# A change to a kernel

A Trainium2 kernel in raw Bass. Each change is traced through the code before it is run; then its result is given, and at the end why.

## The inputs

From the reference program:

~~~python
kernel_name = 'mk_xattn_ffn_d4_seqx_r8_a664a6'
~~~

The reference program's inputs, by name, type and shape:

~~~text
x: float32 [8, 128, 128]
ctx_1024: float32 [8, 128, 128]
mask_Bx1xSxS2_bk0: bool [8, 1, 128, 128]
L0_xattn_Wq: float32 [128, 128]
L0_xattn_Wk: float32 [128, 128]
L0_xattn_Wv: float32 [128, 128]
L0_xattn_Wo: float32 [128, 128]
L0_ffn_Ws: float32 [128, 8]
L0_ffn_bs: float32 [8]
L0_ffn_W1: float32 [8, 128, 512]
L0_ffn_b1: float32 [8, 512]
L0_ffn_W2: float32 [8, 512, 128]
L0_ffn_b2: float32 [8, 128]
L1_xattn_W_q: float32 [128, 128]
L1_xattn_W_k: float32 [128, 128]
L1_xattn_W_v: float32 [128, 128]
L1_xattn_W_proj: float32 [128, 128]
L1_xattn_b_proj: float32 [128]
L1_ffn_w_gate: float32 [384, 128]
L1_ffn_w_up: float32 [384, 128]
L1_ffn_w_down: float32 [128, 384]
L2_xattn_Wq: float32 [128, 128]
L2_xattn_bq: float32 [128]
L2_xattn_Wkv: float32 [128, 256]
L2_xattn_bkv: float32 [256]
L2_xattn_Wo: float32 [128, 128]
L2_xattn_bo: float32 [128]
L2_ffn_centroids: float32 [8, 128]
L2_ffn_ln_g: float32 [8, 128]
L2_ffn_ln_b: float32 [8, 128]
L2_ffn_W1: float32 [8, 128, 512]
L2_ffn_b1: float32 [8, 512]
L2_ffn_W2: float32 [8, 512, 128]
L2_ffn_b2: float32 [8, 128]
L3_xattn_Wq: float32 [16, 128, 8]
L3_xattn_bq: float32 [16, 8]
L3_xattn_Wk: float32 [16, 128, 8]
L3_xattn_bk: float32 [16, 8]
L3_xattn_Wv: float32 [16, 128, 8]
L3_xattn_bv: float32 [16, 8]
L3_xattn_Wo: float32 [128, 128]
L3_xattn_bo: float32 [128]
L3_ffn_routers: float32 [4, 128, 16]
L3_ffn_W1: float32 [16, 128, 512]
L3_ffn_W2: float32 [16, 512, 128]
~~~

## The kernel

This version passes the check below. Parts that the changes do not touch are left out, as marked.

~~~python
import concourse.bass as bass
from concourse import mybir
from contextlib import ExitStack
F32 = mybir.dt.float32
BF16 = mybir.dt.bfloat16
I32 = mybir.dt.int32
U32 = mybir.dt.uint32
U8 = mybir.dt.uint8
ALU = mybir.AluOpType
ACT = mybir.ActivationFunctionType
AX = mybir.AxisListType
P = 128
B = 8
D = 128
# ... lines 15 to 18 left out
F = 512
FC = F // P
QF = 384
QC = QF // P
E8, E16 = 8, 16
SB = 64
NG = 16
XG = 8
GS = E16 * SB // P
NG8 = 12
ORDER = [g for n in range(GS) for g in (n, GS + n)]
ORDER8 = [g for n in range(E8 * SB // P) for g in (n, GS + n)] + list(range(GS + E8 * SB // P, 2 * GS))
# ... lines 31 to 54 left out
        self.before, self.par = before, par
# ... lines 56 to 64 left out
def build(nc, a, out):
    ctx = ExitStack()
    with ctx:
        def sb(name, shape, dt=F32):
            return ctx.enter_context(nc.sbuf_tensor(name, shape, dt))
        sems = {}
        def S(name):
            if name not in sems:
                sems[name] = ctx.enter_context(nc.semaphore(name))
            return sems[name]
        def due(n):
            return not (isinstance(n, int) and n <= 0)
        x = sb("x", [P, B, D])
        xn = sb("xn", [P, B, D])
# ... lines 79 to 85 left out
        o_sb = sb("o_sb", [P, D])
        oT = sb("oT", [P, P])
        scr = sb("scr", [P, 3 * QC * B * P])
        PT = [scr[:, 0:2048].rearrange("p (c n) -> p c n", c=2), scr[:, 6144:8192].rearrange("p (c n) -> p c n", c=2)]
        QT = scr[:, 2048:4096].rearrange("p (c b q) -> p c b q", c=2, b=B)
        Km = scr[:, 4096:6144].rearrange("p (u c v k) -> p u c v k", u=2, c=2, v=HV)
        work = scr[0:E8, 4096:5120]
        brow = scr[0:2 * 8, 4096:4096 + P].rearrange("p (h r) -> p h r", h=HC)
        craw = scr[:, 0:B * D].rearrange("p (b d) -> p b d", b=B)
        fill = sb("fill", [P, B, P], BF16)
        mask8 = sb("mask8", [P, B, P], U8)
        wq = sb("wq", [P, 4, H, ROWS])
        wk = sb("wk", [P, 4, H, ROWS])
        wv = sb("wv", [P, 4, D])
        wo = sb("wo", [P, 4, D])
        bcol = sb("bcol", [P, 8, 2])
        bv = sb("bv", [P, 2, D])
        bo = sb("bo", [P, 3, D])
        ident = sb("ident", [P, P])
        identb = sb("identb", [P, P], BF16)
        tri = sb("tri", [P, P], BF16)
        ones = sb("ones", [P, P])
        onesb = sb("onesb", [P, P], BF16)
        hmask = sb("hmask", [P, HC])
        hmask4 = sb("hmask4", [P, HV])
        ind = sb("ind", [P, 2, 2, HC * P], BF16)
        half = sb("half", [P, B])
        spare = sb("spare", [P, 1])
        stats = sb("stats", [P, B, 6])
        mv = sb("mv", [P, B, 2])
        rstd = sb("rstd", [P, B])
        big = sb("big", [P, 4 * E8 * F])
        wraw = big[:, 2 * E8 * F:2 * E8 * F + 1280].rearrange("p (n d) -> p n d", n=10)
        wqr = big[:, 2 * E8 * F + 1280:2 * E8 * F + 2432].rearrange("p (n k) -> p n k", n=3)
        W1 = {0: big[:, 0:E8 * F], 2: big[:, 2 * E8 * F:3 * E8 * F], 3: big[:, 0:E16 * F]}
# ... lines 121 to 128 stand in the diff
        b8 = sb("b8", [E8, F])
        e8w = sb("e8w", [E8, 3, D])
        rw = sb("rw", [P, 2, E8])
        rw16 = sb("rw16", [P, NT, E16])
        bs8 = sb("bs8", [P, E8])
        lg = sb("lg", [P, B * E16])
        lt = sb("lt", [P, B * E16])
        ohb = sb("ohb", [P, B * E16], BF16)
        r1 = sb("r1", [P, B])
        wtop = sb("wtop", [P, B])
        erev = sb("erev", [P, E16])
        c1 = sb("c1", [P, E16])
        c2 = sb("c2", [P, E16])
        ci = sb("ci", [P, E16], I32)
        slotf = sb("slotf", [P, B])
        slot = sb("slot", [P, B], I32)
        jrow = sb("jrow", [1, NG])
        iot = scr[:, 8448:8448 + P].bitcast(I32)
        iotp = sb("iotp", [P, 1], I32)
        lanes = sb("lanes", [P, P], BF16)
        row = sb("row", [P, 1])
        tiles = sb("tiles", [P, B])
        rowi = sb("rowi", [P, NG], I32)
        groups = sb("groups", [P, NG], BF16)
        far = sb("far", [P, E16])
        blank = sb("blank", [P, 2, NG], BF16)
        jcmp = scr[0:1, 7040:7040 + NG * E16].rearrange("p (j e) -> p j e", j=NG)
        bef = sb("bef", [1, NG])
        be = sb("be", [1, NG], I32)
        lane = sb("lane", [P, B])
        group = sb("group", [P, B])
        tok2 = sb("tok2", [P, B, 2], BF16)
        w3 = sb("w3", [P, B, 3], BF16)
# ... lines 162 to 164 left out
        xs = sb("xs", [P, 2, D])
        xsT = sb("xsT", [P, 2, P])
        hb = sb("hb", [P, F])
        oU = hb
        hs = sb("hs", [P, F])
        hT = sb("hT", [P, F])
        ys = sb("ys", [P, 2, D])
# ... lines 172 to 181 left out
        b1z = hT[:, 0:FC * E8 * (2 * E8 - 1)].rearrange("p (c e z) -> p c e z", c=FC, e=E8)
        KTf = KT[:, :, :, :].rearrange("p c b k -> p (c b k)")
        W1d = [KTf[:, 0:2 * F], KTf[:, 2 * F:4 * F], scr[:, 7296:7296 + 2 * F]]
# ... lines 185 to 194 left out
        xn_d = nc.dram_tensor("xn_d", (B * P + P, D), F32, kind="Internal").ap()
        ya_d = nc.dram_tensor("ya_d", (B * P + NG * P, D), F32, kind="Internal").ap()
        yb_d = nc.dram_tensor("yb_d", (B * P + NG * P, D), F32, kind="Internal").ap()
# ... lines 198 to 210 left out
        bank = [psum[:, n, :] for n in range(8)]
# ... lines 212 to 226 left out
        def pool_attention(pool, L):
            n0 = B * L
            def masked_keys(i):
                for c in range(2):
                    if i >= 2:
                        pool.wait_ge(S(f"weights_ps{c}"), n0 + i - 1)
                    pool.tensor_tensor(Km[:, i % 2, c, :, :], KT[:, c, i, :].unsqueeze(1).to_broadcast([P, HV, P]),
                                       hmask4[:, :].unsqueeze(2).to_broadcast([P, HV, P]), ALU.mult
# ... lines 235 to 238 left out
        def act_xnT(act, m):
            for n in range(2):
                act.wait_ge(S("xnT_ps"), 2 * m + n + 1)
                act.activation(xnT[:, 512 * n:512 * n + 512], bank[n], ACT.Copy).then_inc(S("xnT_copied"), 1)
        def act_attention(act, L):
# ... lines 244 to 250 left out
            def exp(i, c):
# ... lines 252 to 254 left out
                act.activation(PT[i % 2][:, c, :], pair(weights_unit(i, c)), ACT.Exp, scale=SCALE
                               ).then_inc(S(f"exp{c}"), 1)
            def copy_oU(i):
# ... lines 258 to 260 left out
                act.activation(oU[:, :], bank[6], ACT.Copy).then_inc(S("oU_copied"), 1)
            def copy_oT(i):
                act.wait_ge(S("oT_ps"), n0 + i + 1)
                act.activation(oT[:, :], bank[7][:, 0:P], ACT.Copy).then_inc(S("oT_copied"), 1)
# ... lines 265 to 291 left out
        def dve_attention(dve, link, L):
# ... lines 293 to 317 left out
            def normalise(i):
                dve.wait_ge(S("avs_ps"), n0 + i + 1)
                link(dve, dve.reciprocal(rs[:, :].unsqueeze(2), avs[:, :, DH:DH + 1]))
                dve.tensor_tensor(o_sb[:, :].rearrange("p (h d) -> p h d", h=H), avs[:, :, 0:DH],
                                  rs[:, :].unsqueeze(2).to_broadcast([P, H, DH]), ALU.mult
# ... lines 323 to 369 left out
        def pe_attention(pe, L):
# ... lines 371 to 377 left out
            if L == 2:
                pe.wait_ge(S("x_quantised"), 2)
                pe.wait_ge(S("b2_folded"), 1)
# ... lines 381 to 387 left out
            def scores(i, c):
# ... lines 389 to 398 left out
                if L == 1:
                    for r in range(2):
                        ins = pe.matmul(bank[u + r].rearrange("p (j k) -> p j k", j=4), identb[:, :],
                                        fill[:, i, :].unsqueeze(1).to_broadcast([P, 4, P]),
# ... lines 403 to 419 left out
            def weights(i, c):
# ... lines 421 to 434 left out
                for r in range(2):
# ... lines 436 to 440 left out
                    if L == 1:
                        ins = pe.matmul(bank[u + r].rearrange("p (j k) -> p j k", j=4), fill[:, i, :],
                                        identb[:, :].unsqueeze(1).to_broadcast([P, 4, P]),
# ... lines 444 to 528 left out
        def pe_blocks(pe, m):
            n0 = m.before
            w1, w2 = W1[m.layer], W2[m.layer]
            def tokens(j, p):
                pe.wait_ge(S(f"gathered{p}"), m.stored(j, p) + 16)
                if due(n0 + j):
                    pe.wait_ge(S("xsT_copied"), n0 + j)
                pe.transpose(bank[0][:, 0:P], xs[:, p, :], ident[:, :]).then_inc(S("xsT_ps"), 1)
            def hidden(j, p):
                e = expert(pe, m, j)
                pe.wait_ge(S("xsT_copied"), n0 + j + 1)
                pe.matmul(bank[1], xsT[:, p, :], w1[:, bass.ds(e * F, F)], start=True, stop=True
                          ).then_inc(S("h_ps"), 1)
            def transposes(j):
# ... lines 543 to 545 left out
                for c in range(FC):
# ... lines 547 to 554 left out
            def outputs(j, p):
# ... lines 556 to 559 left out
                for c in range(FC):
                    ins = pe.matmul(bank[3][:, 0:D], hT[:, P * c:P * c + P], w2[:, bass.ds(e * F + P * c, D)],
                                    start=c == 0, stop=c == FC - 1)
# ... lines 563 to 586 left out
        def dve_blocks(dve, link, m):
# ... lines 588 to 593 left out
            def copy_xsT(j, p):
# ... lines 595 to 597 left out
                dve.tensor_copy(xsT[:, p, :], bank[0][:, 0:P]).then_inc(S("xsT_copied"), 1)
# ... lines 599 to 605 left out
            def outputs(j, p):
# ... lines 607 to 613 left out
                dve.tensor_tensor(ys[:, p, :], bank[3][:, 0:D], bias, ALU.add).then_inc(S("y_ready"), 1)
# ... lines 615 to 631 left out
        def pe_counts(pe, k, E):
            pe.wait_ge(S("onehot"), k.route + 1)
            pe.matmul(bank[5][:, 0:B * E], tri[:, :], ohb[:, 0:B * E], start=True, stop=False)
            for b in range(B - 1):
                n = B - 1 - b
                pe.matmul(bank[5][:, E * b + E:B * E].rearrange("p (b e) -> p b e", b=n), onesb[:, :],
                          ohb[:, E * b:E * b + E].unsqueeze(1).to_broadcast([P, n, E]),
# ... lines 639 to 643 left out
        def dve_softmax(dve, link, k, E, bias=None):
# ... lines 645 to 648 left out
            else:
                link(dve, dve.tensor_tensor(v(lg), v(bank[4]), bias.unsqueeze(1).to_broadcast([P, B, E]), ALU.add))
            link(dve, dve.tensor_reduce(r1[:, :].unsqueeze(2), v(lg), AX.X, ALU.max))
            dve.tensor_tensor(v(lg), v(lg), r1[:, :].unsqueeze(2).to_broadcast([P, B, E]), ALU.subtract
                              ).then_inc(S("logits_shifted"), 1)
            dve.wait_ge(S("logits_exp"), k.exps + 1)
            link(dve, dve.tensor_reduce(r1[:, :].unsqueeze(2), v(lt), AX.X, ALU.add))
            link(dve, dve.reciprocal(r1[:, :], r1[:, :]))
            return dve.tensor_tensor(v(lt), v(lt), r1[:, :].unsqueeze(2).to_broadcast([P, B, E]), ALU.mult)
# ... lines 658 to 713 left out
        def dve_quantised_weights(dve, link):
            v = wqr[:, :, :].rearrange("p n (k i) -> p (n k) i", i=32)
            wide = lambda t: t[:, :].unsqueeze(2).to_broadcast([P, 36, 32])
            flat = wqr[:, :, :].rearrange("p n k -> p (n k)")
            dve.wait_ge(S("ld_wqr"), 48)
            link(dve, dve.tensor_reduce(wsc[:, :].unsqueeze(2), v, AX.X, ALU.max, apply_absolute_value=True))
            link(dve, dve.tensor_scalar(wsc[:, :], wsc[:, :], 1.0 / WMAX, TINY, ALU.mult, ALU.max))
            link(dve, dve.reciprocal(wrc[:, :], wsc[:, :]))
            link(dve, dve.tensor_tensor(v, v, wide(wrc), ALU.mult))
            link(dve, dve.tensor_scalar(flat, flat, WMAX, -WMAX - 1.0, ALU.min, ALU.max))
            link(dve, dve.tensor_scalar(flat, flat, MAGIC, MAGIC, ALU.add, ALU.subtract))
            dve.tensor_tensor(v, v, wide(wsc), ALU.mult).then_inc(S("wq4"), 1)
        def pe_later_weights(pe):
            pe.wait_ge(S("ld_wt"), 64)
            for n in range(4):
                ins = pe.transpose(bank[2][:, P * n:P * n + P], wraw[:, 6 + n, :], ident[:, :])
            ins.then_inc(S("wt_ps"), 1)
            pe.wait_ge(S("ld_e8w"), 48)
            for n in range(3):
                ins = pe.transpose(bank[3][:, E8 * n:E8 * n + E8], e8w[:, n, :], ident[0:E8, 0:E8])
            ins.then_inc(S("e8w_ps"), 1)
            pe.wait_ge(S("wq4"), 1)
            pe.wait_ge(S("xnT_copied"), 4)
            for n in range(3):
                for t in range(QC):
                    ins = pe.transpose(bank[[0, 1, 5][n]][:, P * t:P * t + P], wqr[:, n, P * t:P * t + P], ident[:, :])
                ins.then_inc(S("wq4T_ps"), 1)
            pe.wait_ge(S("wq4T"), 3)
            pe.wait_ge(S("e8w_copied"), 1)
            pe.wait_ge(S("wt_copied"), 1)
        def act_later_weights(act):
            act.wait_ge(S("wt_ps"), 1)
            for n, dst in enumerate((wq[:, 1, :, 0:DH], wk[:, 1, :, 0:DH])):
                act.activation(dst, bank[2][:, P * n:P * n + P].rearrange("p (h d) -> p h d", h=H), ACT.Copy)
            act.activation(wv[:, 1, :], bank[2][:, 2 * P:3 * P], ACT.Copy)
# ... lines 749 to 754 stand in the diff
                act.activation(wqT[:, n, :], bank[[0, 1, 5][n]][:, 0:QF], ACT.Copy).then_inc(S("wq4T"), 1)
        def scale_of(k):
            return qs[:, k, :] if k < 3 else qo[:, k - 3, :]
        def dve_scale(dve, link, k, unit=None):
            if unit is not None:
                link(dve, dve.tensor_scalar(am[:, 4:5], unit, 1.0 / QMAX, None, ALU.mult))
            dst = scale_of(k)
            dve.wait_ge(S("max_all_ps"), k + 1)
            link(dve, dve.tensor_reduce(am[:, 5:6], bank[7][:, 0:P], AX.X, ALU.max))
            by = 1.0 / QMAX if unit is None else am[:, 4:5]
            link(dve, dve.tensor_scalar(dst[:, 0:1], am[:, 5:6], by, TINY, ALU.mult, ALU.max))
            ins = dve.reciprocal(dst[:, 1:2], dst[:, 0:1])
            if unit is not None:
                link(dve, ins)
                ins = dve.tensor_scalar(dst[:, 1:2], dst[:, 1:2], unit, None, ALU.mult)
            ins.then_inc(S("q_scale"), 1)
            dve.wait_ge(S("q_scale"), k + 1)
            return dst
        def pe_scale(pe, k):
            pe.wait_ge(S("row_max"), k + 1)
            pe.matmul(bank[7][:, 0:P], am[:, 6:7].to_broadcast([P, P]), ident[:, :], start=True, stop=True
                      ).then_inc(S("max_all_ps"), 1)
        def dve_quantised(dve, link):
            dve.memset(magic, MAGIC)
            dve.memset(unmagic, -MAGIC)
            dve.wait_ge(S("xn_ready"), 32)
            dve.tensor_reduce(am[:, 6:7], xn[:, :, :].rearrange("p b d -> p (b d)"), AX.X, ALU.max,
                              apply_absolute_value=True).then_inc(S("row_max"), 1)
            qx = dve_scale(dve, link, 0)
            h0, h1 = xnT[:, 0:512], xnT[:, 512:1024]
            dve.wait_ge(S("xnT_ps"), 7)
            link(dve, dve.tensor_scalar(h0, bank[0], qx[:, 1:2], MAGIC, ALU.mult, ALU.add))
# ... lines 787 to 802 left out
            qu = dve_scale(dve, link, 2, qx[:, 0:1])
            for c in range(QC):
                v = QV[:, c, :]
                dve.wait_ge(S("gate_scaled"), c + 1)
                link(dve, dve.tensor_scalar(v, v, MAGIC, MAGIC + 65535.0, ALU.max, ALU.min))
                link(dve, dve.scalar_tensor_tensor(v, v, MAGIC, QG[:, c, :], ALU.subtract, ALU.mult))
                last = dve.tensor_reduce(rs[:, c:c + 1], v, AX.X, ALU.max, apply_absolute_value=True)
            link(dve, last)
            dve.tensor_reduce(am[:, 6:7], rs[:, 0:QC], AX.X, ALU.max).then_inc(S("row_max"), 1)
            link(dve, dve.tensor_scalar(rs[:, 8:9], qg[:, 0:1], 2.0 ** -16, None, ALU.mult))
            qv = dve_scale(dve, link, 3, rs[:, 8:9])
            for c in range(QC):
                v = QV[:, c, :]
                if c < 2:
                    link(dve, dve.tensor_scalar(v, v, qv[:, 1:2], MAGIC, ALU.mult, ALU.add))
                else:
                    dve.wait_ge(S("act_scaled"), 2)
                dve.wait_ge(S("up_whole"), c + 1)
                ins = dve.scalar_tensor_tensor(v, v, MAGIC, QU[:, c, :], ALU.subtract, ALU.mult)
                link(dve, ins)
                last = dve.tensor_reduce(rs[:, c:c + 1], v, AX.X, ALU.max, apply_absolute_value=True)
            link(dve, last)
            dve.tensor_reduce(am[:, 6:7], rs[:, 0:QC], AX.X, ALU.max).then_inc(S("row_max"), 1)
            link(dve, dve.tensor_tensor(rs[:, 9:10], qv[:, 0:1], qu[:, 0:1], ALU.mult))
            qw = dve_scale(dve, link, 4, rs[:, 9:10])
            for c in range(2):
                v = QV[:, c, :]
                link(dve, dve.tensor_scalar(v, v, qw[:, 1:2], MAGIC, ALU.mult, ALU.add))
                dve.tensor_scalar(v, v, MAGIC, None, ALU.subtract).then_inc(S("o_whole"), 1)
            for n in range(2):
                dve.wait_ge(S("down_ps"), n + 1)
                xv = x[:, 4 * n:4 * n + 4, :].rearrange("p b d -> p (b d)")
                dve.scalar_tensor_tensor(xv, bank[n], qw[:, 0:1], xv, ALU.mult, ALU.add).then_inc(S("x_quantised"), 1)
# ... lines 836 to 849 stand in the diff
                           ).then_inc(S("act_scaled"), 1)
            act.wait_ge(S("gu_ps"), 6)
            act.wait_ge(S("q_scale"), 2)
            qg = scale_of(1)
            act.activation(QG[:, 2, :].rearrange("p (h n) -> p h n", h=2), psum[:, PAIRS[2], :], ACT.Identity,
                           scale=qg[:, 1:2], bias=magic).then_inc(S("gate2_taken"), 1)
            act.wait_ge(S("gate_taken"), 1)
            act.activation(QG[:, 0, :], QG[:, 0, :], ACT.Identity, bias=unmagic).then_inc(S("act_step"), 1)
            for c in range(QC):
                if c == 0:
                    act.wait_ge(S("act_step"), 1)
                else:
                    act.wait_ge(S("gate_whole"), c)
                act.activation(QV[:, c, :], QG[:, c, :], ACT.Sigmoid, scale=qg[:, 0:1]).then_inc(S("act_step"), 1)
                act.wait_ge(S("act_step"), c + 2)
                act.activation(QV[:, c, :], QV[:, c, :], ACT.Identity, scale=65536.0, bias=magic
                               ).then_inc(S("gate_scaled"), 1)
            act.wait_ge(S("q_scale"), 3)
# ... lines 868 to 883 stand in the diff
                pool.wait_ge(S("gate_taken" if c == 1 else "gate2_taken"), 2 if c == 1 else 1)
                pool.tensor_scalar(QG[:, c, :], QG[:, c, :], MAGIC, None, ALU.subtract).then_inc(S("gate_whole"), 1)
            for c in range(QC):
# ... lines 887 to 901 stand in the diff
                for e in experts:
                    if e == 0:
                        pe.wait_ge(S("b1_copied"), 1)
                        pe.matmul(y, ident[0:E8, 0:E8], b28[:, :], start=True, stop=False, skip_group_check=True)
                    for c in range(FC):
                        ins = pe.matmul(y, b1z[:, c, e, E8 - 1 - e:2 * E8 - 1 - e], W2[2][:, F * e + P * c:F * e + P * c + D],
                                        start=False, stop=e == E8 - 1 and c == FC - 1, skip_group_check=True)
                    if e == E8 - 1:
                        ins.then_inc(S("b2_folded_ps"), 1)
            def product(which, n):
                c, k, h = GU[n]
                pe.matmul(bank[k], wqT[:, which, P * c:P * c + P], xnT[:, 512 * h:512 * h + 512], start=True, stop=True
                          ).then_inc(S("gu_ps"), 1)
# ... lines 915 to 929 stand in the diff
                else:
                    pe.wait_ge(S("gate2_taken"), 1)
# ... lines 932 to 941 stand in the diff
                else:
                    pe.wait_ge(S("act_scaled"), 3)
                for b in range(B):
                    ins = pe.matmul(bank[b // 4][:, P * (b % 4):P * (b % 4) + P], QV[:, c, P * b:P * b + P],
                                    wqT[:, 2, P * c:P * c + P], start=c == 0 and b % 4 == 0, stop=c == QC - 1,
                                    skip_group_check=True)
                    if c == QC - 1 and b % 4 == 3:
                        ins.then_inc(S("down_ps"), 1)
        LAY = [M1] + MC
        def order(li):
            return ORDER if li >= 0 else ORDER8
        def chain_group(li, g):
            return LAY[li + 1].before + g
        def static(li, g):
            return order(li)[g] < GS
        def at(li, d):
            return order(li).index(GS + d)
        def staged(li, d):
            return GS * (li + 1) + d + 1
        def rows_in(li, g):
            n = g // XG + 1
            if li >= 0:
                n += NG // XG * li + (NG8 - g % XG + XG - 1) // XG
            return 16 * n
        def staged_experts(engine, li, d):
            _, e = nc.values_load_multi_w_load_instructions(
                be[0:1, 2 * d:2 * d + 2], engines=[engine], min_val=0, max_val=LAY[li + 1].E - 1,
                skip_runtime_bounds_check_because="a count of at most E experts, clamped to E - 1 when written")
            return e
        def sp_chain(sp, li):
            sp.wait_ge(S("rows_out"), 16 * (LAY[li + 1].before + LAY[li + 1].nb - B))
            for n in range(2):
# ... lines 974 to 976 left out
        def act_chain(act, li):
# ... lines 978 to 981 left out
            else:
                for n in range(2):
                    act.wait_ge(S("ohT_ps"), n + 1)
                    act.activation(ohT[:, 512 * n:512 * n + 512], bank[6 + n][0:E8, :], ACT.Copy).then_inc(S("ohT_copied"), 1)
                for n, dst in enumerate((hs, hT)):
                    act.wait_ge(S("bias_ps"), n + 1)
                    act.activation(dst[:, :], bank[6 + n], ACT.Copy).then_inc(S("bias_copied"), 1)
                act.wait_ge(S("ld_e2"), 16 * (1 + FC))
            if li == 0:
                act.wait_ge(S("ld_e3"), 16 * (1 + FC))
            def hidden(g):
# ... lines 993 to 996 left out
                if li < 0:
                    ins = act.activation(hsg[:, g % 2, :], bank[1 + g % 2], ACT.Copy)
                elif li:
                    if g == 0:
                        act.wait_ge(S("wslot_ready"), li)
                    ins = act.activation(hsg[:, g % 2, :], bank[1 + g % 2], ACT.Silu,
                                         scale=wslot[:, ORDER[g]:ORDER[g] + 1])
# ... lines 1004 to 1006 left out
            def outputs(g):
                act.wait_ge(S("y_ps"), chain_group(li, g) + 1)
                act.activation(ysg[:, g, :], bank[[5, 7][g % 2]][:, 0:D], ACT.Copy).then_inc(S("y_ready"), 1)
            def stage(d):
# ... lines 1011 to 1014 left out
                for u, e in enumerate(staged_experts(mybir.EngineType.Activation, li, d)):
                    ins = act.activation(W2d[d % len(W2d)][:, F * u:F * u + F], W2[k.layer][:, bass.ds(e * F, F)], ACT.Copy)
                ins.then_inc(S("w2_staged"), 1)
            ready = [max(at(li, d) - 1, at(li, d - len(W2d)) + 3 if d >= len(W2d) else 0) for d in range(GS)]
            for t in range(k.nb + 2):
# ... lines 1020 to 1023 left out
                for d in range(GS):
                    if ready[d] == t:
                        stage(d)
        def pool_chain(pool, li):
            k = LAY[li + 1]
            pool.wait_ge(S("group1_ready"), k.route + 1)
            pool.tensor_tensor(tokg[:, :, :, :], group1[:, :, :].unsqueeze(2).to_broadcast([P, B, 2, NG]),
                               tok2[:, :, :].unsqueeze(3).to_broadcast([P, B, 2, NG]), ALU.mult
                               ).then_inc(S("tokg_ready"), 1)
            if li > 0:
                pool.wait_ge(S("w3_ready"), li)
                pool.tensor_tensor(wg[:, :, :, :], group1[:, :, :].unsqueeze(3).to_broadcast([P, B, NG, 3]),
                                   w3[:, :, :].unsqueeze(2).to_broadcast([P, B, NG, 3]), ALU.mult
# ... lines 1037 to 1040 left out
            for g, q in enumerate(order(li)):
# ... lines 1042 to 1055 left out
            for g, q in enumerate(order(li)):
# ... lines 1057 to 1059 left out
        def dve_chain(dve, link, li):
# ... lines 1061 to 1063 left out
            wide = lambda t: t[:, :].unsqueeze(2).to_broadcast([P, B, E])
            over = lambda t: t[:, 0:E].unsqueeze(1).to_broadcast([P, B, E])
            def choose():
# ... lines 1067 to 1071 left out
                link(dve, dve.tensor_reduce(r1[:, :].unsqueeze(2), v(lg), AX.X, ALU.max))
# ... lines 1073 to 1075 left out
                else:
# ... lines 1077 to 1079 left out
                    dve.tensor_reduce(wrest[:, :].unsqueeze(2), v(lt), AX.X, ALU.add).then_inc(S("exp_summed"), 1)
                    link(dve, dve.scalar_tensor_tensor(v(lg), v(lg), TIE, over(erev), ALU.is_ge, ALU.mult))
                link(dve, dve.tensor_reduce(r1[:, :].unsqueeze(2), v(lg), AX.X, ALU.max))
                dve.tensor_tensor(v(ohb), v(lg), wide(r1), ALU.is_equal).then_inc(S("onehot"), 1)
            def slots():
                e1, e2 = c1[:, 0:E], c2[:, 0:E]
                dve.wait_ge(S("counts"), k.route + 1)
                link(dve, dve.tensor_scalar(e1, bank[5][:, 256:256 + E], float(SB), 1.0 / SB, ALU.max, ALU.mult))
                link(dve, dve.tensor_scalar(e1, e1, 0.5 + 0.5 / SB, MAGIC, ALU.subtract, ALU.add))
# ... lines 1089 to 1091 left out
                link(dve, dve.scalar_tensor_tensor(e1, e1, float(SB), far[:, 0:E], ALU.mult, ALU.add))
                rank = v(bank[5])
                link(dve, dve.scalar_tensor_tensor(v(lg), rank, float(SB), over(c1), ALU.is_ge, ALU.mult))
                link(dve, dve.tensor_tensor(v(lg), rank, v(lg), ALU.add))
                link(dve, dve.tensor_tensor(v(lg), v(lg), v(ohb), ALU.mult))
                link(dve, dve.tensor_reduce(slotf[:, :].unsqueeze(2), v(lg), AX.X, ALU.add))
                link(dve, dve.scalar_tensor_tensor(slotf[:, :], r1[:, :], -float(SB), slotf[:, :], ALU.mult, ALU.add))
# ... lines 1099 to 1105 left out
                dve.tensor_tensor(group1[:, :, :], groups[:, :].unsqueeze(1).to_broadcast([P, B, NG]),
                                  group[:, :].unsqueeze(2).to_broadcast([P, B, NG]), ALU.is_equal
                                  ).then_inc(S("group1_ready"), 1)
                dve.tensor_tensor(lane1[:, :, :], lanes[:, :].unsqueeze(1).to_broadcast([P, B, P]),
                                  lane[:, :].unsqueeze(2).to_broadcast([P, B, P]), ALU.is_equal
                                  ).then_inc(S("lane1_ready"), 1)
            def tokens_of_slots():
                dve.wait_ge(S("tok_ps"), k.route + 1)
                dve.tensor_scalar(rowi[:, :], bank[4][:, 256:256 + NG], float(B * P), None, ALU.min
                                  ).then_inc(S("rowi_ready"), 1)
                dve.tensor_copy(tok[:, :], bank[4][:, 256:256 + NG]).then_inc(S("tok_ready"), 1)
            def experts_of_blocks():
                n = NG
                j = jcmp[:, :, 0:E]
                link(dve, dve.tensor_tensor(j, c2[0:1, 0:E].unsqueeze(1).to_broadcast([1, n, E]),
                                            jrow[:, :].unsqueeze(2).to_broadcast([1, n, E]), ALU.is_le))
                link(dve, dve.tensor_reduce(bef[:, :].unsqueeze(2), j, AX.X, ALU.add))
                dve.tensor_scalar(be[:, :], bef[:, :], float(E - 1), None, ALU.min).then_inc(S("block_experts"), 1)
            def weights_of_slots():
                dve.wait_ge(S("wslot_ps"), li)
                dve.tensor_reduce(wslot[:, :].unsqueeze(2), bank[5][:, 384:384 + 3 * NG].rearrange("p (g n) -> p g n", n=3),
                                  AX.X, ALU.add).then_inc(S("wslot_ready"), 1)
            def next_weights():
                dve.wait_ge(S("exp_summed"), li + 1)
                link(dve, dve.reciprocal(wtop[:, :], wrest[:, :]))
                if li == NT - 1:
                    return
                link(dve, dve.tensor_copy(w3[:, :, 0], wtop[:, :]))
                link(dve, dve.tensor_tensor(wrest[:, :], wtop[:, :], w3[:, :, 0], ALU.subtract))
                link(dve, dve.tensor_copy(w3[:, :, 1], wrest[:, :]))
                link(dve, dve.tensor_tensor(wrest[:, :], wrest[:, :], w3[:, :, 1], ALU.subtract))
                dve.tensor_copy(w3[:, :, 2], wrest[:, :]).then_inc(S("w3_ready"), 1)
            def copy_xsT(g):
                n = chain_group(li, g)
# ... lines 1140 to 1154 stand in the diff
                else:
                    ins = dve.tensor_copy(hTg[:, g % 2, :], bank[[3, 6][g % 2]])
                ins.then_inc(S("hT_copied"), 1)
            def stage(d):
                if d == 0:
                    dve.wait_ge(S("block_experts"), k.route + 1)
                if d >= len(W1d):
                    dve.wait_ge(S("h_ps"), chain_group(li, at(li, d - len(W1d))) + 1)
                for u, e in enumerate(staged_experts(mybir.EngineType.DVE, li, d)):
                    if li < 0:
                        dve.tensor_copy(nbd[:, d, :, u:u + 1], nb1[:, :, bass.ds(e, 1)])
                    ins = dve.tensor_copy(W1d[d % len(W1d)][:, F * u:F * u + F], W1[k.layer][:, bass.ds(e * F, F)])
                ins.then_inc(S("w1_staged"), 1)
            choose()
            if li < 0:
                finish_layernorm(dve, 6, xn, xn2)
            slots()
            tokens_of_slots()
            experts_of_blocks()
            if li > 0:
                weights_of_slots()
            if li >= 0:
# ... lines 1177 to 1184 stand in the diff
            for t in range(k.nb + 1):
                if t > 0:
                    copy_hT(t - 1)
                if t + 1 < k.nb:
                    copy_xsT(t + 1)
                for d in range(1, GS):
                    if ready[d] == t:
                        stage(d)
            if li < 0:
                dve.wait_ge(S("x_plus"), 3)
                for n in range(2):
                    dve.wait_ge(S(f"yt_ld{n}"), 16)
                    h = slice(4 * n, 4 * n + 4)
                    last = dve.tensor_tensor(x[:, h, :], x[:, h, :], yt[:, h, :], ALU.add)
                link(dve, last)
            if li == NT - 1:
                for n in range(2):
                    dve.wait_ge(S(f"yt_ld{n}"), 16 * (NT + 1))
                    h = slice(4 * n, 4 * n + 4)
                    link(dve, dve.tensor_tensor(yt[:, h, :], yt[:, h, :],
                                                wtop[:, h].unsqueeze(2).to_broadcast([P, 4, D]), ALU.mult))
                    dve.tensor_tensor(x[:, h, :], x[:, h, :], yt[:, h, :], ALU.add).then_inc(S("x_final"), 1)
        def pe_chain(pe, li):
            k = LAY[li + 1]
            def weights(w, ring, g, u):
                q = order(li)[g]
                if q < GS:
                    return w[k.layer][:, F * (2 * q + u):F * (2 * q + u) + F]
                return ring[(q - GS) % len(ring)][:, F * u:F * u + F]
            for n in range(2):
                half_tiles = range(4 * n, 4 * n + 4)
                if li > 0:
                    pe.wait_ge(S(f"yt_ld{n}"), 16 * (li + 1))
# ... lines 1218 to 1223 left out
                pe.wait_ge(S("ld_rw16"), 16)
            pe_logits(pe, k, rw16[:, li, :] if li >= 0 else rw[:, 1, :], k.E)
            pe_counts(pe, k, k.E)
            if li < 0:
                for b in range(B):
                    ins = pe.matmul(bank[6 + b // 4][0:E8, P * (b % 4):P * (b % 4) + P], ohb[:, E8 * b:E8 * b + E8],
                                    identb[:, :], start=True, stop=True)
                    if b % 4 == 3:
                        ins.then_inc(S("ohT_ps"), 1)
                pe.wait_ge(S("b2_folded"), 1)
                for b in range(B):
                    pe.wait_ge(S("ohT_copied"), b // 4 + 1)
                    ins = pe.matmul(bank[6 + b // 4][:, P * (b % 4):P * (b % 4) + P], ohT[:, P * b:P * b + P], b2p[:, :],
                                    start=True, stop=True)
                    if b % 4 == 3:
                        ins.then_inc(S("bias_ps"), 1)
            pe.wait_ge(S("lane1_ready"), k.route + 1)
            pe.wait_ge(S("tokg_ready"), k.route + 1)
            for n in range(2):
                pe.matmul(bank[4][:, 256:256 + NG], identb[:, :], blank[:, n, :], start=n == 0, stop=False)
            for b in range(B):
                for n in range(2):
                    ins = pe.matmul(bank[4][:, 256:256 + NG], lane1[:, b, :], tokg[:, b, n, :],
                                    start=False, stop=b == B - 1 and n == 1)
            ins.then_inc(S("tok_ps"), 1)
            if li > 0:
                pe.wait_ge(S("wg_ready"), li)
                for b in range(B):
                    ins = pe.matmul(bank[5][:, 384:384 + 3 * NG], lane1[:, b, :], wg[:, b, :, :].rearrange("p g n -> p (g n)"),
                                    start=b == 0, stop=b == B - 1)
                ins.then_inc(S("wslot_ps"), 1)
            if li == 0:
# ... lines 1256 to 1262 stand in the diff
                pe.wait_ge(S("xsT_copied"), n)
                pe.transpose(bank[0][:, 0:P], xsg[:, g % XG, :], ident[:, :]).then_inc(S("xsT_ps"), 1)
            def hidden(g):
                n = chain_group(li, g)
                if not static(li, g):
                    pe.wait_ge(S("w1_staged"), staged(li, order(li)[g] - GS))
                pe.wait_ge(S("xsT_copied"), n + 1)
                if g > 1:
                    pe.wait_ge(S("h_ready"), n - 1)
                for u in range(2):
                    rows = slice(SB * u, SB * u + SB)
                    ins = pe.matmul(bank[1 + g % 2][rows, :], xsT[:, g % 2, rows],
                                    weights(W1, W1d, g, u), start=True, stop=True)
                ins.then_inc(S("h_ps"), 1)
            def transposes(g):
                n = chain_group(li, g)
                pe.wait_ge(S("h_ready"), n + 1)
                if g > 1:
                    pe.wait_ge(S("hT_copied"), n - 1)
                for c in range(FC):
                    ins = pe.transpose(bank[[3, 6][g % 2]][:, P * c:P * c + P], hsg[:, g % 2, P * c:P * c + P],
                                       ident[:, :])
                ins.then_inc(S("hT_ps"), 1)
            def outputs(g):
                n = chain_group(li, g)
                pe.wait_ge(S("hT_copied"), n + 1)
                if not static(li, g):
                    pe.wait_ge(S("w2_staged"), staged(li, order(li)[g] - GS))
                if g > 1:
                    pe.wait_ge(S("y_ready"), n - 1)
                for c in range(FC):
                    for u in range(2):
                        ins = pe.matmul(bank[[5, 7][g % 2]][SB * u:SB * u + SB, 0:D],
                                        hTg[:, g % 2, P * c + SB * u:P * c + SB * u + SB],
                                        weights(W2, W2d, g, u)[:, P * c:P * c + D],
                                        start=c == 0, stop=c == FC - 1, skip_group_check=True)
# ... lines 1299 to 1310 left out
        def load_experts(sp, L):
            k = f"L{L}_ffn_"
            sp.dma_start(W1[L].rearrange("p (e f) -> p e f", e=E8), a[k + "W1"].rearrange("e d f -> d e f")
                         ).then_inc(S(f"ld_e{L}"), 16)
            for c in range(FC):
                sp.dma_start(W2[L].rearrange("p (e c d) -> p e c d", e=E8, c=FC)[:, :, c, :],
# ... lines 1317 to 1319 left out
        def _(sp):
# ... lines 1321 to 1325 left out
            for n, ap in ((2, hc(a["L2_xattn_bq"])), (6, hc(a["L2_xattn_bkv"][0:D])),
# ... lines 1327 to 1339 left out
            sp.dma_start(bs8[:, :], row(a[k + "bs"]).to_broadcast([P, E8])).then_inc(S("ld_b0"), 16)
# ... lines 1341 to 1345 left out
            sp.dma_start(wraw[:, 3, :], a["L2_xattn_Wkv"][:, 0:D]).then_inc(S("ld_w"), 16)
            for n, k in ((4, "L3_xattn_Wq"), (5, "L3_xattn_Wk")):
                sp.dma_start(wraw[:, n, :].rearrange("p (h k) -> p h k", h=H), hdk(a[k])).then_inc(S("ld_w"), 16)
            sp.dma_start(wv[:, 2, :], a["L2_xattn_Wkv"][:, D:2 * D]).then_inc(S("ld_wv"), 16)
# ... lines 1350 to 1352 left out
            sp.dma_start(bv[:, 0, :], row(a["L2_xattn_bkv"][D:2 * D]).to_broadcast([P, D])).then_inc(S("ld_bo"), 16)
            sp.dma_start(bv[:, 1, :], a["L3_xattn_bv"].rearrange("h (a d) -> a (h d)", a=1).to_broadcast([P, D])
                         ).then_inc(S("ld_bo"), 16)
            for n, k in enumerate(["L1_xattn_b_proj", "L2_xattn_bo", "L3_xattn_bo"]):
                sp.dma_start(bo[:, n, :], row(a[k]).to_broadcast([P, D])).then_inc(S("ld_bo"), 16)
# ... lines 1358 to 1361 left out
            sp.dma_start(b1r[:, :, :].rearrange("p e f -> p (e f)"),
                         a[k + "b1"].rearrange("e (a f) -> a (e f)", a=1).to_broadcast([P, E8 * F])
                         ).then_inc(S("ld_b0"), 16)
            sp.dma_start(b2r[:, :, :].rearrange("p e d -> p (e d)"),
                         a[k + "b2"].rearrange("e (a d) -> a (e d)", a=1).to_broadcast([P, E8 * D])
# ... lines 1367 to 1369 left out
            for t in (xn_d, ya_d, yb_d):
                sp.dma_start(t[B * P:B * P + P, :], hT[:, 0:D]).then_inc(S("spare_cleared"), 16)
# ... lines 1372 to 1378 left out
            sp.dma_start(W1[3].rearrange("p (e f) -> p e f", e=E16), a["L3_ffn_W1"].rearrange("e d f -> d e f")
# ... lines 1380 to 1383 left out
            for c in range(FC):
                sp.dma_start(W2[3].rearrange("p (e c d) -> p e c d", e=E16, c=FC)[:, :, c, :],
# ... lines 1386 to 1396 left out
        def _(pool):
# ... lines 1398 to 1435 left out
            pool.tensor_scalar(groups[:, :], iot[:, 0:NG], -float(GS), None, ALU.add)
            pool.tensor_scalar(far[:, :], iot[:, 0:E16], -float(SB), float(SB * (E16 - 1)), ALU.mult, ALU.add)
            pool.tensor_copy(row[:, :], iotp[:, :])
            pool.tensor_scalar(blank[:, 0, :], iot[:, 0:NG], float(P), float(B * P), ALU.mult, ALU.add)
            pool.tensor_scalar(tiles[:, :], iot[:, 0:B], float(P), -float(P * (B + GS)), ALU.mult, ALU.add)
            pool.tensor_copy(blank[:, 1, :], iotp[:, 0:1].to_broadcast([P, NG]))
# ... lines 1442 to 1461 left out
        def _(act):
# ... lines 1463 to 1465 left out
            for n in range(2):
                act.wait_ge(S("ctx_ps"), n + 1)
                act.activation(ctxT[:, 512 * n:512 * n + 512], bank[n], ACT.Copy).then_inc(S("ctx_copied"), 1)
            act.wait_ge(S("bcol_ps"), 1)
            act.activation(bcol[:, :, :].rearrange("p n c -> p (n c)"), bank[2][:, 0:16], ACT.Copy
# ... lines 1471 to 1508 left out
        def _(pe):
# ... lines 1510 to 1523 left out
            for L in range(4):
                pe_attention(pe, L)
                if L == 0:
                    pe.wait_ge(S("ld_b0"), 64)
                    pe.wait_ge(S("ld_e0"), 16 * (1 + FC))
# ... lines 1529 to 1539 left out
_OUT = (B, P, D)
# ... lines 1541 to 1554 left out
~~~

## The check

Each version is built for the chip and then run in the instruction-level simulator with its race detector on. The run must end, and the outputs must be finite and agree with the reference within bounds. A version can fail by a data race, a semaphore race, a deadlock, NaN or inf, wrong values, a read of memory that it has not written, or a refusal by the build. The simulator fills memory that was never written with NaN and refuses most reads of bytes that still belong to an earlier tile. The race detector takes semaphore waits and drains, with what follows from them, as order. Queue order serves between TensorE's matmuls and transposes, except in the row-tile case below; on another engine it does not order a compute instruction's write after an earlier compute instruction's read, whatever the distance. It also counts as data races, when nothing orders them, two engines on one PSUM bank and 32-partition quadrant, reads included; two matmuls from different row tiles of one tiling mode into one bank and quadrant; and two Pool instructions in which different Q7 cores both read or both write the same 16 partitions, the cores being counted from each operand's start partition. A wait on an engine's compute instruction covers its earlier compute instructions. Most reads of SBUF or PSUM bytes last written under another tensor's name are refused, padding included.

## Change 1, to the kernel above

~~~diff
--- before.py
+++ after.py
@@ -121,8 +121,8 @@
         W2 = {0: big[:, E8 * F:2 * E8 * F], 2: big[:, 3 * E8 * F:4 * E8 * F], 3: big[:, E16 * F:2 * E16 * F]}
         b1r = sb("b1r", [P, E8, F])
         b2r = sb("b2r", [P, E8, D])
-        nb1 = sb("nb1", [P, FC, E8])
-        nbd = sb("nbd", [P, GS, FC, 2])
+        nb1 = sb("nb1", [P, FC + 1, E8])
+        nbd = sb("nbd", [P, GS, FC + 1, 2])
         b28 = sb("b28", [E8, D])
         b2p = sb("b2p", [E8, D])
         lnT = sb("lnT", [P, 2, E8])
@@ -749,6 +749,7 @@
             act.activation(wo[:, 1, :], bank[2][:, 3 * P:4 * P], ACT.Copy).then_inc(S("wt_copied"), 1)
             act.wait_ge(S("e8w_ps"), 1)
             act.activation(lnT[:, :, :].rearrange("p n e -> p (n e)"), bank[3][:, 0:2 * E8], ACT.Copy)
+            act.activation(nb1[:, FC, :], bank[3][:, 0:E8], ACT.Copy)
             act.activation(rw[:, 1, :], bank[3][:, 2 * E8:3 * E8], ACT.Copy).then_inc(S("e8w_copied"), 1)
             for n in range(3):
                 act.wait_ge(S("wq4T_ps"), n + 1)
@@ -836,14 +837,6 @@
             dve.wait_ge(S("x_quantised"), 2)
         def act_quantised(act):
             act.activation(spare[:, :], half[:, 0:1], ACT.Sigmoid)
-            for e in range(E8):
-                act.wait_ge(S("b1_folded_ps"), e + 1)
-                w = W1[2][:, F * e:F * e + F]
-                act.activation(w, w, ACT.Copy, scale=lnT[:, 0, e:e + 1]).then_inc(S("w1_folded"), 1)
-            b1p = bank[6][:, 0:FC * E8].rearrange("p (c e) -> p c e", c=FC)
-            act.activation(nb1[:, :, :], b1p, ACT.Copy, scale=-1.0)
-            act.wait_ge(S("b1z_clear"), 1)
-            act.activation(b1z[:, :, :, E8 - 1], b1p, ACT.Copy).then_inc(S("b1_copied"), 1)
             act.wait_ge(S("xnT_ps"), 8)
             act.wait_ge(S("q_scale"), 1)
             act.activation(xnT[:, 512:1024], bank[1], ACT.Identity, scale=scale_of(0)[:, 1:2], bias=magic
@@ -868,16 +861,21 @@
             for c in range(QC):
                 act.activation(QU[:, c, :].rearrange("p (h n) -> p h n", h=2), psum[:, PAIRS[c], :], ACT.Identity,
                                scale=scale_of(2)[:, 1:2], bias=magic).then_inc(S("up_taken"), 1)
+            b1p = bank[6][:, 0:FC * E8].rearrange("p (c e) -> p c e", c=FC)
+            act.wait_ge(S("b1_folded_ps"), 1)
+            act.activation(nb1[:, 0:FC, :], b1p, ACT.Copy, scale=-1.0)
+            act.wait_ge(S("b1z_clear"), 1)
+            act.activation(b1z[:, :, :, E8 - 1], b1p, ACT.Copy).then_inc(S("b1_copied"), 1)
             act.wait_ge(S("q_scale"), 4)
             act.activation(QV[:, 2, :], QV[:, 2, :], ACT.Identity, scale=scale_of(3)[:, 1:2], bias=magic
                            ).then_inc(S("act_scaled"), 1)
-            act.wait_ge(S("b2_folded_ps"), 1)
-            act.activation(b2p[:, :], bank[6][0:E8, P:P + D], ACT.Copy).then_inc(S("b2_folded"), 1)
             act.wait_ge(S("q_scale"), 5)
             act.activation(QV[:, 2, :], QV[:, 2, :], ACT.Identity, scale=scale_of(4)[:, 1:2], bias=magic
                            ).then_inc(S("act_step"), 1)
             act.wait_ge(S("act_step"), QC + 2)
             act.activation(QV[:, 2, :], QV[:, 2, :], ACT.Identity, bias=unmagic).then_inc(S("act_scaled"), 1)
+            act.wait_ge(S("b2_folded_ps"), 1)
+            act.activation(b2p[:, :], bank[6][0:E8, P:P + D], ACT.Copy).then_inc(S("b2_folded"), 1)
         def pool_quantised(pool):
             pool.memset(hT[:, :], 0.0).then_inc(S("b1z_clear"), 1)
             for c in range(1, QC):
@@ -887,15 +885,16 @@
                 pool.wait_ge(S("up_taken"), c + 1)
                 pool.tensor_scalar(QU[:, c, :], QU[:, c, :], MAGIC, None, ALU.subtract).then_inc(S("up_whole"), 1)
         def pe_quantised(pe):
-            def fold_b1():
+            def fold_b1(experts):
                 p = lambda c, e: bank[6][:, E8 * c + e:E8 * c + e + 1]
-                for c in range(FC):
+                for c in range(FC if experts[0] == 0 else 0):
                     pe.matmul(bank[6][:, E8 * c:E8 * c + E8], b8[:, P * c:P * c + P], ident[0:E8, 0:E8],
                               start=c == 0, stop=False, skip_group_check=True)
-                for e in range(E8):
+                for e in experts:
                     for c in range(FC):
                         ins = pe.matmul(p(c, e), W1[2][:, F * e + P * c:F * e + P * c + P], lnT[:, 1, e:e + 1],
                                         start=False, stop=True, skip_group_check=True)
+                if experts[-1] == E8 - 1:
                     ins.then_inc(S("b1_folded_ps"), 1)
             def fold_b2(experts):
                 y = bank[6][0:E8, P:P + D]
@@ -915,15 +914,16 @@
             pe.wait_ge(S("ld_e2"), 16 * (1 + FC))
             pe.wait_ge(S("ld_b2"), 32)
             pe.wait_ge(S("oU_copied"), 2 * B)
-            fold_b1()
             pe_xnT(pe, 3, "xn_ready", 3 * B)
             pe_scale(pe, 0)
+            fold_b1(range(0, 1))
             pe.wait_ge(S("wq4T"), 3)
             for n in range(6):
                 if n % 3 == 0:
                     pe.wait_ge(S("xnT_copied"), 7 + n // 3)
                 product(0, n)
             pe_scale(pe, 1)
+            fold_b1(range(1, 2))
             for c in range(QC):
                 if c < 2:
                     pe.wait_ge(S("gate_taken"), c + 1)
@@ -932,10 +932,11 @@
                 product(1, c)
                 product(1, c + 3)
             pe_scale(pe, 2)
-            fold_b2(range(0, 5))
+            fold_b1(range(2, E8))
             pe_scale(pe, 3)
-            fold_b2(range(5, E8))
+            fold_b2(range(0, 6))
             pe_scale(pe, 4)
+            fold_b2(range(6, E8))
             for c in range(QC):
                 if c < 2:
                     pe.wait_ge(S("o_whole"), c + 1)
@@ -1140,15 +1141,23 @@
                 dve.wait_ge(S("xsT_ps"), n + 1)
                 if g > 1:
                     dve.wait_ge(S("h_ps"), n - 1)
-                dve.tensor_copy(xsT[:, g % 2, :], bank[0][:, 0:P]).then_inc(S("xsT_copied"), 1)
+                if li < 0:
+                    two = lambda t: t.rearrange("p (u s) -> p u s", u=2)
+                    ins = dve.tensor_tensor(two(xsT[:, g % 2, :]), two(bank[0][:, 0:P]),
+                                            lane_columns(g)[:, FC, :].unsqueeze(2).to_broadcast([P, 2, SB]), ALU.mult)
+                else:
+                    ins = dve.tensor_copy(xsT[:, g % 2, :], bank[0][:, 0:P])
+                ins.then_inc(S("xsT_copied"), 1)
+            def lane_columns(g):
+                q = order(li)[g]
+                return nb1[:, :, 2 * q:2 * q + 2] if q < GS else nbd[:, q - GS, :, :]
             def copy_hT(g):
                 n = chain_group(li, g)
                 dve.wait_ge(S("hT_ps"), n + 1)
                 if g > 1:
                     dve.wait_ge(S("y_ps"), n - 1)
                 if li < 0:
-                    q = order(li)[g]
-                    b = nb1[:, :, 2 * q:2 * q + 2] if q < GS else nbd[:, q - GS, :, :]
+                    b = lane_columns(g)[:, 0:FC, :]
                     four = lambda t: t.rearrange("p (c u s) -> p c u s", c=FC, u=2)
                     ins = dve.tensor_tensor(four(hTg[:, g % 2, :]), four(bank[[3, 6][g % 2]]),
                                             b.unsqueeze(3).to_broadcast([P, FC, 2, SB]), ALU.max)
@@ -1177,8 +1186,6 @@
                 next_weights()
             if li == 0:
                 dve.wait_ge(S("ld_e3"), 16 * (1 + FC))
-            if li < 0:
-                dve.wait_ge(S("w1_folded"), E8)
             ready = [max(at(li, d) - 3, at(li, d - len(W1d)) + 1 if d >= len(W1d) else 0) for d in range(GS)]
             stage(0)
             copy_xsT(0)
@@ -1256,7 +1263,6 @@
                 pe.wait_ge(S("ld_e3"), 16 * (1 + FC))
             if li < 0:
                 pe.wait_ge(S("bias_copied"), 2)
-                pe.wait_ge(S("w1_folded"), E8)
             def tokens(g):
                 n = chain_group(li, g)
                 pe.wait_ge(S(f"rows_in{g % XG}"), rows_in(li, g))
~~~

### Trace

1. The hunks, in order.
- `nb1` grows to `[P, FC + 1, E8]` and `nbd` to `[P, GS, FC + 1, 2]`.
- `act_later_weights` adds a copy of `bank[3][:, 0:E8]` into `nb1[:, FC, :]`.
- `act_quantised` loses the eight scalings of `W1[2]` (`w1_folded`). Its bias copies move after `up_taken`, and its `b2p` copy moves to the end.
- `pe_quantised` cuts `fold_b1` into experts 0, 1 and 2..7, and `fold_b2` into 0..5 and 6..7 (bank 6, `b1_folded_ps`).
- `copy_xsT` multiplies by `lane_columns(g)[:, FC, :]` for `li < 0`. `copy_hT` uses the first FC columns.
- The `w1_folded` waits of DVE and PE go.

2. Is the algebra kept? `lnT` is filled from `bank[3][:, 0:2 * E8]`, so `lnT[:, 0, e]` is `bank[3][:, e]`, which is now also `nb1[:, FC, e]`. The old code scaled row d of expert e's `W1`. The new one scales row d of `xsT`, whose columns 0..63 and 64..127 belong to experts 2q and 2q+1. `hidden` sums over d, so the product is the same. `fold_b1` always read the unscaled weights with `lnT[:, 1, e:e + 1]`; that holds. The bias goes through `max(h, -b1)` in columns 0..3, as before.

3. Operands: `two(bank[0][:, 0:P])` is the one PSUM tensor; `nb1`/`nbd` and `xsT` are SBUF. The Trainium skill's PSUM page allows VectorE at most one tensor input from PSUM, and this has one. All three views are `[P, 2, 64]`. Growth is 32 + 64 bytes per partition. `lane_columns` is defined below `copy_xsT` but before its first call. Legal.

4. Does `nb1[:, FC, :]` have a writer ordered before its reads? It is written before the `rw` copy carrying `e8w_copied`, for which PE waits. DVE reads it only in the li = -1 chain, after many waits on PE. `nb1[:, 0:FC, :]` is written by ACT before `b1_copied`; PE waits for that before `fold_b2`, and then produces `down_ps`, which DVE awaits. Ordered.

5. `b1_folded_ps`: the increment now stands outside the expert loop, under `if experts[-1] == E8 - 1`. The calls end at experts 0, 1 and 7, so one increment meets `wait_ge(..., 1)`. Bank 6: c = 0 starts with `start=True` in the first call only, and later calls accumulate. `fold_b2` raises `start` again at e == 0, clearing the bank's bits, but after waiting `b1_copied`; by then b1 is complete and ACT has read it. The collision of ACT with PE on bank 6 closes with the same wait.

6. Could the new places deadlock? ACT's bias copies wait for PE's third `fold_b1`, which follows `pe_scale(2)`. `pe_scale(2)` needs row_max 3; the printed DVE lines after it need `gate_scaled`, which ACT issues before the bias copies. `pe_scale(3)` comes after `fold_b1` and before `fold_b2`. ACT then waits `q_scale` 4, which `pe_scale(3)` feeds. `fold_b2(0..5)` needs `b1_copied`, issued before that wait. `pe_scale(4)` needs `act_scaled` 2, after `q_scale` 4. ACT's `b2p` copy waits `b2_folded_ps`, after `pe_scale(4)`; nothing PE needs before that follows it on ACT. No cycle.

7. Removed waits: does `W1[2]` still reach DVE's `stage` in order after its DMA? PE waits `ld_e2` in `pe_quantised`, and DVE later waits on `down_ps`. Closed. With no ACT write to `W1[2]`, nothing else was guarded.

8. `nbd` is now read earlier: in `copy_xsT(g)`, not only in `copy_hT(g)`. Formerly `hT_ps` of g implied `hidden(g)`, which waits `w1_staged` for that d. Is the new read also after the staging? `ORDER8` with 4 pairs is [0, 8, 1, 9, 2, 10, 3, 11, 12, 13, 14, 15], so `at` for d = 0..7 is 1, 3, 5, 7, 8, 9, 10, 11. `len(W1d)` is 3. `ready` is:
- d0: 0, d1: 0, d2: 2
- d3: max(4, 2) = 4
- d4: max(5, 4) = 5
- d5: max(6, 6) = 6
- d6: max(7, 7 + 1) = 8
- d7: max(8, 8 + 1) = 9
In trip t DVE issues `copy_hT(t - 1)`, `copy_xsT(t + 1)`, then the stagings of t.

9. Program order: d6 is staged at the end of t = 8 and `copy_xsT(10)` is in t = 9; d7 at the end of t = 9 and `copy_xsT(11)` in t = 10. The values are issued first, so no slot is read before its write is issued. Completion is another matter: the Trainium skill's VectorE page says the DRAIN does not make a same-engine read-after-write safe. It reports one intervening op removing the staleness on the chip, but the check counts waits and drains.

10. Which wait of `copy_xsT(g)` covers the staging? It waits `xsT_ps` ≥ n + 1 and `h_ps` ≥ n - 1. `tokens(g)` on PE waits `xsT_copied` ≥ n, that is `copy_xsT(g - 1)`, and that covers earlier DVE instructions.
- First: `stage(0)` precedes `copy_xsT(0)`; `copy_xsT(1)` is covered.
- d1, g = 3: staged in t = 0, before `copy_xsT(2)` in t = 1. Covered.
- Middle, d4, g = 8: staged in t = 5, before `copy_xsT(7)` in t = 6. Covered.
- d5, g = 9: staged in t = 6, before `copy_xsT(8)` in t = 7. Covered.
- d6, g = 10: staged in t = 8, after `copy_xsT(9)` in that same trip. Not covered.
- d7, g = 11: staged in t = 9, after `copy_xsT(10)`. Not covered.

11. Does another chain cover d6? `h_ps` ≥ n - 1 is `hidden(8)`, whose wait is for `w1_staged` of d4. `hidden(9)` waits for d5. Only `hidden(10)` waits for d6, and it needs `xsT_copied` of g = 10 first. `copy_hT(8)`, between the two, waits `hT_ps` of 8 and `y_ps` of 6, neither of which needs d6. The one remaining path is `outputs(8)`, which waits on `copy_hT(8)`, if PE issued it before `tokens(10)`. PE's loop (lines 1299 to 1310) is left out. The other engines' printed bounds, `k.nb + 1` for DVE with `copy_hT(t - 1)` and `k.nb + 2` for ACT, suggest a pipeline with outputs two trips behind, so `outputs(8)` would fall after `tokens(10)`. The gather's wait behind `rows_in` is left out too.

12. So `dve.tensor_copy(nbd[:, d, :, u:u + 1], ...)` for d = 6 and 7 and the read of `nbd[:, 6, FC, :]` in `copy_xsT` have only the DVE queue between them on the printed lines. Printed neighbours guard such dependencies with `link` or a self-wait, as `dve_scale` does on `q_scale`. Values would probably come out right, since the large `W1d` copy and `copy_hT` lie between.

13. Weighing: the fold, counts, bank 6, shapes and order of the quantised part close. What stays open is the read of `nbd` by `copy_xsT(10)` and `copy_xsT(11)`, staged only one trip earlier because of the three-slot ring. The forecast is a data race on `nbd`, with the unseen PE loop as the main way to a pass.

Verdict before the run: it fails with a data race (chance of passing: 24 in 100).

### Result

The version failed with a data race.

~~~text
RaceCondition: Single-core race (core 0)
READ(nbd) without proper synchronization with prior op WRITE(nbd) which is DVE instruction #609, but this READ is only synchronized with DVE instructions through #608.
Prior Instruction I-4130 : DVE TensorCopy out=[dt.float32@nbd_set+60:[[80, 128], [2, 5]]] in=[dt.float32@nb1_set:R[DVE_tmp_4133][[40, 128], [8, 5]]] 
Current Instruction I-4163 : DVE TensorTensor wait:S[h_ps]>=17 out=[dt.float32@xsT_set:[[256, 128], [1, 128]]] in=[dt.float32@psum_set:[[4096, 128], [1, 128]], dt.float32@nbd_set+68:[[80, 128], [1, 2], [0, 64]]] op=AluOpType.mult  update:S[xsT_copied]++1
~~~

## Trying a fix

Steps 10 and 12 found it: the write at nbd+60 is DVE #609, `stage(6)` with u = 0, and the read at nbd+68 is `copy_xsT(10)`, whose h_ps >= 17 reaches only #608. The repair here waits for the staging's own `w1_staged`, for `copy_xsT(11)` too.

~~~diff
--- before.py
+++ after.py
@@ -1143,4 +1143,6 @@
                     dve.wait_ge(S("h_ps"), n - 1)
                 if li < 0:
+                    if not static(li, g):
+                        dve.wait_ge(S("w1_staged"), staged(li, order(li)[g] - GS))
                     two = lambda t: t.rearrange("p (u s) -> p u s", u=2)
                     ins = dve.tensor_tensor(two(xsT[:, g % 2, :]), two(bank[0][:, 0:P]),
~~~

For d = 6 the wait asks for 7 and for d = 7 it asks for 8; each count comes from the last copy of that staging, which covers both `nbd` writes. Every staging is issued in an earlier trip than its read, or before the loop, so DVE cannot block itself. Increments beyond the count come from the same queue in order. The remaining risk is a second fault in the moved ACT copies or the removed `w1_folded` waits. Chance of passing: 86 in 100.

The patched version passed the check.

The run confirms that waiting for `w1_staged` clears the race; it was not run on a chip. "whose h_ps >= 17 reaches only #608" names the wrong wait, as far as the printed lines show: that count is `hidden(8)`, whose own wait reaches back to `copy_xsT(8)`. The further reach comes through `xsT_ps` and `tokens(10)`, to `copy_xsT(9)`, likely #608; PE's loop is left out. The patch cures the fault; `copy_xsT` of a staged group now also waits for that staging's `W1d` copies. No run tested d = 7 alone.

## Why change 1 failed

The message gives the rule: a DVE read is synchronized with an earlier DVE write only as far as a wait or a drain reaches ("only synchronized with DVE instructions through #608"). Before the change, `copy_hT(g)` alone read `nbd`, after `hT_ps`, which follows `hidden(g)` and its `w1_staged` wait.

On a chip, the VectorE skill page reports same-engine staleness that one intervening op removes. Here `W1d` copies and `copy_hT(8)` intervene, so probably only the checker objects. Not run.

The trace in hindsight. The forecast was right. Step 10 decided it: d = 6, "staged in t = 8, after `copy_xsT(9)` in that same trip". Step 2's "belong to experts 2q and 2q+1" holds only for the static groups: a staged group's experts are read from `be` and its columns from `nbd`; the product is still the same. Step 11 rested on left-out lines, PE's loop and the gather's wait behind `rows_in`. The result settles that doubt for g = 10: neither `outputs(8)` nor the gather covers the staging, as synchronization ends at #608. Step 12's d = 7 has the same shape by count, but the message names only d = 6; the patched version's wait covers it too. Step 12's "probably come out right" was not run.

To carry over. When a change moves a read of a staged buffer to an earlier stage of a pipelined loop, recount for each staging which wait or drain covers its write, even when both instructions are on VectorE.
